# A change to a kernel

A Trainium2 kernel in raw Bass. Each change is traced through the code before it is run; then its result is given, and at the end why.

## The inputs

From the reference program:

~~~python
kernel_name = 'mk_gnn_preln_d2_gnn_r16_a24de4'
~~~

The reference program's inputs, by name, type and shape:

~~~text
x: float32 [6250, 256]
src: int32 [100000]
dst: int32 [100000]
L0_gnn_W0_self: float32 [256, 256]
L0_gnn_W0_neigh: float32 [256, 256]
L0_gnn_b0: float32 [256]
L0_gnn_W1_self: float32 [256, 256]
L0_gnn_W1_neigh: float32 [256, 256]
L0_gnn_b1: float32 [256]
L0_gnn_W2_self: float32 [256, 256]
L0_gnn_W2_neigh: float32 [256, 256]
L0_gnn_b2: float32 [256]
L1_gnn_Wq: float32 [256, 256]
L1_gnn_bq: float32 [256]
L1_gnn_Wk: float32 [256, 256]
L1_gnn_bk: float32 [256]
L1_gnn_Wv: float32 [256, 256]
L1_gnn_bv: float32 [256]
L1_gnn_Wo: float32 [256, 256]
L1_gnn_bo: float32 [256]
L1_gnn_W1: float32 [256, 512]
L1_gnn_b1: float32 [512]
L1_gnn_W2: float32 [512, 256]
L1_gnn_b2: float32 [256]
L1_gnn_bn1_g: float32 [256]
L1_gnn_bn1_b: float32 [256]
L1_gnn_bn2_g: float32 [256]
L1_gnn_bn2_b: float32 [256]
~~~

## The kernel

This version passes the check below. Parts that the changes do not touch are left out, as marked.

~~~python
from contextlib import ExitStack
import concourse.bass as bass
from concourse import mybir
P = 128
ALU = mybir.AluOpType
ACT = mybir.ActivationFunctionType
AX = mybir.AxisListType
F32 = mybir.dt.float32
BF16 = mybir.dt.bfloat16
I32 = mybir.dt.int32
BIG = 1.0e30
EPS = 1e-5
SLOPE = 0.2
HEADS = 8
BJ = 4
BE = P * BJ
SLOTS = 7
AHEAD = 4
CHUNKS = 14
def gnn_kernel(nc, x, src, dst, sage_w, sage_b, Wq, bq, Wk, bk, Wv, bv, Wo, bo, W1, b1, W2, b2,
               bn1_g, bn1_b, bn2_g, bn2_b, out):
    N, D = x.shape
    E = src.shape[0]
    DF = W1.shape[1]
    C = D // HEADS
    KD, KF = D // P, DF // P
    NT = -(-N // P)
    NP = NT * P
    NL = N - (NT - 1) * P
    NB = -(-E // BE)
    EP = NB * BE
    VS = D + HEADS
    AUX = 2 * HEADS + 1
    CB = NB // CHUNKS
    CE = CB * BE
    CP = CHUNKS * HEADS
    COLS = NB * BJ
    BT = 4
    BN = BT * P
    BATCHES = NT // BT
    GO = 7
    ROUNDS = NB // SLOTS
    assert NB % SLOTS == 0 and NB % CHUNKS == 0 and KD == 2 and CP <= P
# ... lines 44 to 50 stand in the diff
    vs_table = dram("vs_table", (NP, VS))
    v_edges = dram("v_edges", (NB, P, BJ * D))
    dst_ext = dram("dst_ext", (1, EP + 2), I32)
    src_ext = dram("src_ext", (1, EP), I32)
    with ExitStack() as ctx:
        def sb(name, shape, dt=F32):
            return ctx.enter_context(nc.sbuf_tensor(name, shape, dt))
        def ps(name, shape):
            return ctx.enter_context(nc.psum_tensor(name, shape, F32))
        def sem(name):
            return ctx.enter_context(nc.semaphore(name))
        hN_words, ring_words = NT * D, SLOTS * BJ * VS
        T = CE + 2
        arena_words = 4 * T + T // 2 + 2 * COLS * HEADS
        arena = sb("arena", [P, arena_words])
        o_late = 2 * T
        h_nodes = arena[:, 0:hN_words].rearrange("p (t d) -> p t d", d=D)
        o_ring = hN_words
        ring = arena[:, o_ring:o_ring + ring_words].rearrange("p (s w) -> p s w", w=VS)
        o_w = o_ring + ring_words
        w_sage = arena[:, o_w:o_w + 3 * 2 * KD * D].rearrange("p (l k d) -> p l k d", l=3, k=2 * KD)
        o_q = o_w + 3 * 2 * KD * D
        w_qkv = arena[:, o_q:o_q + KD * 3 * D].rearrange("p (k d) -> p k d", k=KD)
        x_rows_o = o_q + KD * 3 * D
        dst_b = arena[:, 0:SLOTS * BE].bitcast(I32).rearrange("p (s e) -> p s e", e=BE)
        alpha_t = arena[0:CP, 0:CE]
        fwd_t = arena[0:CP, T:T + CE]
        bwd_t = arena[0:CP, 2 * T:2 * T + CE]
        dst_t = arena[0:CP, 3 * T:4 * T].bitcast(I32)
        keep_t = arena[0:CP, 4 * T:4 * T + T // 2].bitcast(BF16)
        alpha_k = arena[:, T:T + COLS * HEADS].rearrange("p (k q) -> p k q", q=CP)
        max_e = arena[:, 2 * T:2 * T + COLS * HEADS].rearrange("p (k h) -> p k h", h=HEADS)
        o_se = 4 * T + T // 2
        s_src = arena[:, o_se:o_se + COLS * HEADS].rearrange("p (k h) -> p k h", h=HEADS)
        s_dst = arena[:, o_se + COLS * HEADS:o_se + 2 * COLS * HEADS].rearrange("p (k h) -> p k h", h=HEADS)
        aux_e = arena[:, 0:COLS * AUX].rearrange("p (k a) -> p k a", a=AUX)
        assert COLS * AUX <= 2 * T and x_rows_o + 7 * D <= o_se and ring_words <= 2 * COLS * HEADS
        h_cols = arena[:, o_late:o_late + hN_words].rearrange("p (t f n) -> p t f n", f=KD, n=P)
        v_ring = arena[:, o_se:o_se + SLOTS * BJ * (D + AUX)].rearrange("p (s w) -> p s w", w=D + AUX)
        o_f1 = o_late + hN_words
        f1 = arena[:, o_f1:o_f1 + 2 * KF * BN].rearrange("p (i m n) -> p i m n", i=2, m=KF)
        sums = arena[:, COLS * AUX:COLS * AUX + D + AUX]
        assert o_f1 + 2 * KF * BN <= o_se and COLS * AUX + D + AUX <= o_late
        o_late_w = o_se + SLOTS * BJ * (D + AUX)
        w_o = arena[:, o_late_w:o_late_w + KD * D].rearrange("p (k d) -> p k d", k=KD)
        w_1 = arena[:, o_late_w + KD * D:o_late_w + KD * (D + DF)].rearrange("p (k d) -> p k d", k=KD)
        w_2 = arena[:, o_late_w + KD * (D + DF):o_late_w + KD * (D + DF) + KF * D].rearrange("p (k d) -> p k d", k=KF)
        assert o_late_w + KD * (D + DF) + KF * D <= arena_words
        b_sage = sb("b_sage", [1, 3, D])
        b_qkv = arena[:, x_rows_o:x_rows_o + 3 * D]
        hln = arena[:, x_rows_o + 3 * D:x_rows_o + 4 * D]
        lhs_q = arena[:, x_rows_o + 4 * D:x_rows_o + 5 * D].rearrange("p (k n) -> p k n", n=P)
        cols = sb("cols", [P, 5 * KD + KF + KD])
        ident = sb("ident", [P, P])
# ... lines 105 to 110 left out
        zero_r = sb("zero_r", [P, D + AUX], BF16)
        ones_row = sb("ones_row", [1, P])
        src_e = sb("src_e", [P, COLS + SLOTS * BJ], I32)
        dst_i = sb("dst_i", [P, COLS], I32)
        dst_e = sb("dst_e", [P, COLS])
        idx = sb("idx", [P, 2, SLOTS * BJ], I32)
        onehot = sb("onehot", [P, BJ, P])
# ... lines 118 to 125 stand in the diff
        qk = sb("qk", [P, 2 * D])
        vs_tile = sb("vs_tile", [P, VS])
        small = sb("small", [P, 64])
        bn6 = sb("bn6", [P, KD, NT, 6])
        bn2 = sb("bn2", [P, NT, 2])
        rstd = sb("rstd", [P, NT])
        shift = sb("shift", [P, NT])
        crow = tiles3[0:1, 0:6 * CP].rearrange("a (k q) -> a k q", k=6)
        ccol = sb("ccol", [P, 8])
        banks = ps("banks", [P, 8, 512])
        agg, dense, dense2, aux_ps = (banks[:, i, :] for i in (0, 2, 3, 4))
        tp, tp_q = (banks[:, i, :].rearrange("p (k n) -> p k n", n=P) for i in (1, 5))
        qk_ps = banks[:, 6, :]
# ... lines 139 to 143 left out
        def col(name, k):
            return cols[:, col_of[name][0] + k:col_of[name][0] + k + 1]
        const_in = sem("const_in")
        ext_in = sem("ext_in")
        edges_in = sem("edges_in")
        pads_made = sem("pads_made")
        passed = sem("passed")
# ... lines 151 to 157 stand in the diff
                eng.wait_ge(semaphore, value)
        def first_and_rest(eng, n, body):
            body(0)
            with eng.Fori(1, n) as t:
                body(t)
        def pipeline(eng, n, depth, step):
            for t in range(depth):
                step(t)
            with eng.Fori(depth, n) as t:
# ... lines 167 to 169 left out
        def there(t):
            return not isinstance(t, int) or 0 <= t < NT
# ... lines 172 to 178 left out
        for i, (w, b) in enumerate(((Wq, bq), (Wk, bk), (Wv, bv))):
            setup_dmas.append((w_qkv[:, :, i * D:(i + 1) * D], w.rearrange("(k p) n -> p k n", p=P)))
            setup_dmas.append((b_qkv[:, i * D:(i + 1) * D], b.rearrange("(a d) -> a d", a=1).broadcast_to([P, D])))
        for name, (at, k, v) in col_of.items():
            for i in range(k):
                setup_dmas.append((cols[:, at + i:at + i + 1], v[i * P:(i + 1) * P].rearrange("(p a) -> p a", a=1)))
        CONSTS = 16 * len(setup_dmas)
        def setup_sync(sp):
            sp.dma_start(dst_ext[0:1, 1:1 + E].rearrange("a (r c) -> (a r) c", r=32),
# ... lines 188 to 210 stand in the diff
            pool.iota(node_id[:], [[P, NT]], 0, 1, allow_small_or_imprecise_dtypes=True).then_inc(consts_made, 1)
            pool.memset(zero_l[:], 0.0).then_inc(consts_made, 1)
            pool.memset(zero_r[:], 0.0).then_inc(consts_made, 1)
# ... lines 214 to 225 stand in the diff
                step[0] += 1
# ... lines 227 to 300 stand in the diff
                     turned=NT, lhs_made=NT, out_done=NT, h_made=NT, stored=16 * NT, landed=16 * BJ * ROUNDS)
        W = {n: sem(n) for n in TOTAL if n != "landed"}
        landed = [sem(f"landed{s}") for s in range(SLOTS)]
        x_in = sem("x_in")
        x1_stats = sem("x1_stats")
        def since(name, w, v):
            return v + w * TOTAL[name]
        def gathers(pool, w, table, width, may_fill):
            IR = SLOTS * BJ
            def stage_indices(first, half):
                pool.tensor_copy(idx[:, half, :], src_e[:, bass.ds(first, IR)]).then_inc(W["staged"], 1)
# ... lines 312 to 314 left out
            def rounds(i2):
                for half in range(2):
                    i = i2 * 2 + half
                    pool.wait_ge(W["staged"], since("staged", w, i + 1))
                    for s in range(SLOTS):
                        may_fill(i, s)
                        apart(pool)
                        for j in range(BJ):
                            k = s * BJ + j
                            pool.indirect_dma_start(ring[:, k, 0:width], None, table,
                                                    bass.IndirectOffsetOnAxis(idx[:, half, k:k + 1], 0)).then_inc(landed[s], 16)
                    stage_indices((i + 1) * IR, 1 - half)
            first_and_rest(pool, ROUNDS // 2, rounds)
        def pairs_of(eng, i):
            return eng.value_load(need[0:1, bass.ds(i, 1)], min_val=0, max_val=BJ * (NB + NT + 1))
        def relay(sp, w):
            sp.sem_inc(W["slots_free"], AHEAD)
            with sp.Fori(0, ROUNDS) as i:
                for s in range(SLOTS):
                    sp.wait_ge(W["onehot_used"], since("onehot_used", w, pairs_of(sp, i * SLOTS + s + AHEAD)))
# ... lines 335 to 337 left out
        def span(eng, t):
            b0 = eng.value_load(tile_block[0:1, bass.ds(t, 1)], min_val=0, max_val=NB - 1)
            b1 = eng.value_load(tile_block[0:1, bass.ds(t + 1, 1)], min_val=0, max_val=NB - 1)
            return b0, b1
        def base_and_span(dve, w, t):
            b0, b1 = span(dve, t)
            if w > 0 or not isinstance(t, int) or t > 0:
                dve.wait_ge(W["onehot_made"], since("onehot_made", w, (b0 + t) * BJ))
            dve.tensor_scalar(iota_t[:], iota_n[:], tile_base[:, bass.ds(t, 1)], None, ALU.add).then_inc(W["base_moved"], 1)
            return b0, b1
        def onehots(dve, w, t, b0, b1, behind_first=None):
            dve.wait_ge(W["base_moved"], since("base_moved", min(w, 3), t + 1))
            apart(dve)
            def of_block(b):
                for j in range(BJ):
                    dve.wait_ge(W["onehot_used"], since("onehot_used", w, (b + t) * BJ + j + 1))
                    dve.tensor_scalar(onehot[:, j, :], iota_t[:], dst_e[:, bass.ds(b * BJ + j, 1)], None,
                                      ALU.is_equal).then_inc(W["onehot_made"], 1)
            if behind_first is None:
                with dve.Fori(b0, b1 + 1) as b:
                    of_block(b)
            else:
                of_block(b0)
                behind_first()
                with dve.If(b0 < b1):
# ... lines 363 to 369 stand in the diff
            gathers(pool, l, tables[l], D, may_fill)
        def sage_sync(sp, l):
# ... lines 372 to 380 stand in the diff
                b0, b1 = span(pe, t)
                wait(pe, W["mean_made"], since("mean_made", l, t))
                pe.matmul(agg[:, 0:D + 1], zero_l[:], zero_r[:, 0:D + 1], start=True, stop=False)
                with pe.Fori(b0, b1 + 1) as b:
                    pe.wait_ge(W["rows_ready"], since("rows_ready", l, b + 1))
                    for j in range(BJ):
                        pe.wait_ge(W["onehot_made"], since("onehot_made", l, (b + t) * BJ + j + 1))
                        pe.matmul(agg[:, 0:D + 1], onehot[:, j, :], ring[:, (b % SLOTS) * BJ + j, 0:D + 1],
                                  start=False, stop=False).then_inc(W["onehot_used"], 1)
                pe.matmul(agg[:, 0:D + 1], zero_l[:], zero_r[:, 0:D + 1], start=False, stop=True).then_inc(W["agg_done"], 1)
            def turn(t):
                wait(pe, W["lhs_made"], since("lhs_made", l, t))
                pe.wait_ge(W["self_made"], since("self_made", l, t + 1))
                for k in range(KD):
                    pe.transpose(tp[:, KD + k, :], h_self[:, k * P:(k + 1) * P], ident[:])
                pe.wait_ge(W["mean_made"], since("mean_made", l, t + 1))
                for k in range(KD):
                    last = pe.transpose(tp[:, k, :], mean[:, k * P:(k + 1) * P], ident[:])
                last.then_inc(W["turned"], 1)
            def products(t):
                wait(pe, W["h_made"], since("h_made", l, t))
                pe.matmul(dense[:, 0:D], ones_row[:], b_sage[0:1, l, :], start=True, stop=False)
# ... lines 403 to 425 left out
        def sage_vector(dve, l):
            def means(t):
                dve.wait_ge(W["agg_done"], since("agg_done", l, t + 1))
                dve.tensor_scalar(small[:, 0:1], agg[:, D:D + 1], 1.0, None, ALU.max).then_inc(W["deg"], 1)
                dve.wait_ge(W["deg"], since("deg", l, 2 * t + 1))
                dve.reciprocal(small[:, 1:2], small[:, 0:1]).then_inc(W["deg"], 1)
                dve.wait_ge(W["deg"], since("deg", l, 2 * t + 2))
                wait(dve, W["turned"], since("turned", l, t))
                dve.tensor_scalar(mean[:], agg[:, 0:D], small[:, 1:2], None, ALU.mult).then_inc(W["mean_made"], 1)
            def residual(t):
                dve.wait_ge(x_in, 16 * t + 16)
                dve.wait_ge(W["out_done"], since("out_done", l, t + 1))
                dve.tensor_tensor(h_nodes[:, t, :], dense[:, 0:D], x_tile[:], ALU.add).then_inc(W["h_made"], 1)
                dve.wait_ge(W["h_made"], since("h_made", l, t + 1))
                apart(dve)
                dve.bn_stats(stats6, h_nodes[:, t, :]).then_inc(x1_stats, 1)
                dve.wait_ge(x1_stats, 2 * t + 1)
                apart(dve)
                dve.bn_aggr(mean_var, stats6).then_inc(x1_stats, 1)
                dve.wait_ge(x1_stats, 2 * t + 2)
                dve.tensor_scalar(var_eps, mean_var[:, 1:2], EPS, None, ALU.add).then_inc(Q["var"], 1)
# ... lines 447 to 466 left out
        def sage_scalar(act, l):
            to = (tables[l + 1].rearrange("(t p) d -> t p d", p=P) if l < 2 else x1_dram)
            def own_rows(t):
                wait(act, W["turned"], since("turned", l, t))
                act.activation(h_self[:], h_nodes[:, t, :], ACT.Copy).then_inc(W["self_made"], 1)
# ... lines 472 to 475 left out
            def store(t):
                act.wait_ge(W["h_made"], since("h_made", l, t + 1))
                act.dma_start(to[t], h_nodes[:, t, :]).then_inc(W["stored"], 16)
            def step(t):
                own_rows(t)
                take_turned(t)
                act.wait_ge(W["out_done"], since("out_done", l, t + 1))
                apart(act)
                act.activation(h_nodes[:, t, :], dense[:, 0:D], ACT.Relu).then_inc(W["h_made"], 1)
# ... lines 485 to 491 stand in the diff
            def last_layer_step(t):
                if there(t - 6):
                    values_out_scalar(act, t - 6)
                if there(t - 1):
                    own_rows(t - 1)
                if there(t - 4):
                    norm_scalar(act, t - 4)
# ... lines 499 to 512 left out
        Q = {n: sem(f"q_{n}") for n in ("var", "sqrt", "fold", "h_made", "turned", "lhs_made", "out_done",
                                        "taken", "step", "s_made", "hln_out", "vs_out")}
        stats6, mean_var, var_eps, root, scale1, shift1 = (
            small[:, a:b] for a, b in ((40, 46), (46, 48), (48, 49), (49, 50), (50, 51), (51, 52)))
        def norm_fold_vector(dve, t):
# ... lines 518 to 520 left out
            dve.reciprocal(scale1, root).then_inc(Q["fold"], 1)
            dve.wait_ge(Q["fold"], 2 * t + 1)
            dve.scalar_tensor_tensor(shift1, mean_var[:, 0:1], -1.0, scale1, ALU.mult, ALU.mult).then_inc(Q["fold"], 1)
            dve.wait_ge(Q["fold"], 2 * t + 2)
            apart(dve)
        def norm_scalar(act, t):
            wait(act, Q["turned"], t)
            wait(act, Q["hln_out"], 16 * t)
            act.wait_ge(Q["fold"], 2 * t + 2)
            apart(act)
            act.activation(hln, h_nodes[:, t, :], ACT.Relu, bias=shift1, scale=scale1).then_inc(Q["h_made"], 1)
            act.wait_ge(Q["h_made"], t + 1)
            act.dma_start(hln_dram[t], hln).then_inc(Q["hln_out"], 16)
        def turn_normed_tensor(pe, t):
            pe.wait_ge(Q["h_made"], t + 1)
            wait(pe, Q["lhs_made"], t)
            for k in range(KD):
                last = pe.transpose(tp_q[:, k, :], hln[:, k * P:(k + 1) * P], ident[:])
# ... lines 539 to 556 left out
        def project_vector(dve, t):
            dve.wait_ge(Q["out_done"], t + 1)
            dve.tensor_tensor(qk[:], qk_ps, b_qkv[:, 0:2 * D], ALU.add).then_inc(Q["step"], 1)
            wait(dve, Q["vs_out"], 16 * t)
            dve.tensor_tensor(vs_tile[:, 0:D], dense2[:, 0:D], b_qkv[:, 2 * D:3 * D], ALU.add).then_inc(Q["taken"], 1)
            dve.wait_ge(Q["step"], t * 4 + 1)
            dve.tensor_tensor(qk[:, 0:D], qk[:, 0:D], qk[:, D:2 * D], ALU.mult).then_inc(Q["step"], 1)
            dve.wait_ge(Q["step"], t * 4 + 2)
            dve.tensor_reduce(small[:, 8:8 + HEADS], qk[:, 0:D].rearrange("p (h c) -> p h c", h=HEADS), AX.X,
                              ALU.add).then_inc(Q["step"], 1)
            dve.wait_ge(Q["step"], t * 4 + 3)
            dve.tensor_scalar(s_node[:, t, :], small[:, 8:8 + HEADS], float(C) ** -0.5, None, ALU.mult).then_inc(Q["step"], 1)
# ... lines 569 to 571 left out
        A = {n: sem(f"a_{n}") for n in ("s_taken", "zeroed", "sd_added",
                                        "node_made", "dst_ready")}
        a_stored = [sem(f"a_stored{s}") for s in range(SLOTS)]
        sp_in = [sem(f"sp_in{s}") for s in range(SLOTS)]
        VS_DONE = 16 * NT
        def gather_values_gpsimd(pool):
            pool.wait_ge(Q["vs_out"], VS_DONE)
            def may_fill(i, s):
                wait(pool, a_stored[s], i * 16)
                pool.wait_ge(A["s_taken"], i * SLOTS + s + 1)
            gathers(pool, 3, vs_table, VS, may_fill)
        dst_loaded, scan_step = sem("dst_loaded"), sem("scan_step")
        same, ends = ccol[0:CP, 3:4], (ccol[0:CP, 6:7], ccol[0:CP, 7:8])
        def scan_marks_sync(sp):
# ... lines 586 to 588 left out
            sp.wait_ge(W["stored"], since("stored", 2, 16 * NT))
            for c in range(CHUNKS):
                sp.dma_start(dst_t[c * HEADS:(c + 1) * HEADS, 0:T],
                             dst_ext[0:1, c * CE:c * CE + T].broadcast_to([HEADS, T])).then_inc(dst_loaded, 16)
            sp.dma_start(dst_i[:].rearrange("p (b j) -> p b j", j=BJ),
                         dst_ext[0:1, 0:EP].rearrange("a (b p j) -> (a p) b j", p=P, j=BJ)).then_inc(dst_loaded, 16)
        def scan_marks_vector(dve):
            def link(step, ins):
                ins.then_inc(scan_step, 1)
                dve.wait_ge(scan_step, step)
# ... lines 599 to 605 left out
        def gather_values_sync(sp):
            def one_round(i):
                for s in range(SLOTS):
                    b = i * SLOTS + s
                    sp.wait_ge(W["onehot_used"], since("onehot_used", 3, pairs_of(sp, b)))
                    sp.dma_start(dst_b[:, s, :], dst_ext[0:1, bass.ds(b * BE + 1, BE)].broadcast_to([P, BE])).then_inc(sp_in[s], 16)
# ... lines 612 to 615 left out
            sp.wait_ge(sp_in[SLOTS - 1], ROUNDS * 16)
            sp.sem_inc(A["dst_ready"], 1)
        def gather_values_scalar(act):
            act.sem_inc(A["s_taken"], SLOTS)
# ... lines 620 to 626 left out
        def gather_values_vector(dve):
# ... lines 628 to 630 left out
            with dve.Fori(0, NT) as t:
                b0, b1 = span(dve, t)
                dve.tensor_copy(small[:, 16:17], node_id[:, bass.ds(t, 1)]).then_inc(A["node_made"], 1)
# ... lines 634 to 640 left out
                def add(b):
                    dve.wait_ge(W["onehot_used"], since("onehot_used", 3, (b + t) * BJ + 2 * BJ))
                    at_b = s_dst[:, bass.ds(b * BJ, BJ), :].rearrange("p k h -> p (k h)")
                    dve.tensor_tensor(at_b, at_b, aux_ps[:, 0:BJ * HEADS], ALU.add).then_inc(A["sd_added"], 1)
# ... lines 645 to 663 left out
        B = {n: sem(f"b_{n}") for n in ("step", "turned", "taken", "alpha", "scan", "row", "rowps",
# ... lines 665 to 668 left out
        def softmax_tensor(pe):
# ... lines 670 to 676 left out
            for d in range(2):
# ... lines 678 to 682 left out
                pe.matmul(dense2[0:CP, 0:1], crow[0:1, 5, :], ones_row[0:1, 0:1], start=True, stop=True).then_inc(B["colps"], 1)
# ... lines 684 to 690 left out
        def softmax_scalar(act):
# ... lines 692 to 695 left out
            for g in range(BG):
                act.wait_ge(B["back"], g + 1)
                to = max_e.rearrange("p (c k) h -> p k c h", c=CHUNKS)[:, g * BJ:(g + 1) * BJ]
                act.activation(to, turn_bank(g)[:, :, 0:CP].rearrange("p j (c h) -> p j c h", h=HEADS), ACT.Copy).then_inc(B["back_taken"], 1)
# ... lines 700 to 703 left out
        def softmax_vector(dve):
            steps = [0]
            def link(ins):
                steps[0] += 1
                ins.then_inc(B["step"], 1)
                dve.wait_ge(B["step"], steps[0])
            dve.wait_ge(A["sd_added"], NB + NT)
            dve.wait_ge(A["s_taken"], SLOTS + NB)
# ... lines 712 to 720 left out
            for d in range(2):
# ... lines 722 to 730 left out
                dve.tensor_tensor(ccol[0:CP, 1:2], in_edge, same, ALU.add).then_inc(B["scan"], 1)
# ... lines 732 to 736 left out
                to, of = (slice(1, CP), slice(0, CP - 1)) if d == 0 else (slice(0, CP - 1), slice(1, CP))
# ... lines 738 to 753 left out
            dve.tensor_tensor(own, own, aux_e[:, :, 2 * HEADS:AUX].broadcast_to([P, COLS, HEADS]),
                              ALU.mult).then_inc(B["aux_made"], 1)
        C2 = {n: sem(f"c_{n}") for n in ("aux_there", "rows_ready", "agg_done", "agg_taken", "step", "attn_made", "v_in", "hln_in",
                                         "turned", "lhs_made", "out_done", "h_made", "stats")}
        late_in = sem("late_in")
        def weigh_sync(sp):
            sp.wait_ge(B["exps"], 2)
            for to, of in ((w_o, Wo), (w_1, W1), (w_2, W2)):
                sp.dma_start(to, of.rearrange("(k p) n -> p k n", p=P)).then_inc(late_in, 16)
# ... lines 763 to 768 left out
        def weigh_gpsimd(pool):
            pool.wait_ge(B["aux_made"], 1)
            with pool.Fori(0, ROUNDS) as i:
                for s in range(SLOTS):
# ... lines 773 to 778 left out
                    pool.tensor_tensor(v, v, w.broadcast_to([P, BJ, HEADS, C]), ALU.mult).then_inc(C2["rows_ready"], 1)
# ... lines 780 to 813 left out
        def weigh_vector(dve):
# ... lines 815 to 821 left out
            def attention(t):
                dve.wait_ge(C2["agg_taken"], t + 1)
                dve.tensor_scalar(own, sums[:, D + HEADS:D + 2 * HEADS], sums[:, D + 2 * HEADS:D + AUX], 1.0,
                                  ALU.subtract, ALU.add).then_inc(step, 1)
                dve.wait_ge(step, t * STEPS + 1)
                dve.tensor_tensor(den, sums[:, D:D + HEADS], own, ALU.add).then_inc(step, 1)
                dve.wait_ge(C2["v_in"], 16 * t + 16)
                dve.tensor_tensor(heads(x_tile[:]), heads(x_tile[:]), spread(own), ALU.mult).then_inc(step, 1)
                dve.wait_ge(step, t * STEPS + 2)
                dve.reciprocal(den, den).then_inc(step, 1)
                dve.wait_ge(step, t * STEPS + 4)
                dve.tensor_tensor(x_tile[:], x_tile[:], sums[:, 0:D], ALU.add).then_inc(step, 1)
                dve.wait_ge(step, t * STEPS + 5)
                wait(dve, C2["turned"], t)
                dve.tensor_tensor(heads(mean[:]), heads(x_tile[:]), spread(den), ALU.mult).then_inc(C2["attn_made"], 1)
# ... lines 837 to 847 left out
        def tile_stats(dve, t, done):
            nodes = NL if isinstance(t, int) and t == NT - 1 else P
            for f in range(KD):
                dve.bn_stats(bn6[:, f, t, :], h_cols[:, t, f, 0:nodes]).then_inc(done, 1)
        def weigh_scalar(act):
            def step(t):
                if there(t):
                    wait(act, C2["attn_made"], t)
                    act.dma_start(x_tile[:], vs_table.rearrange("(t p) d -> t p d", p=P)[t, :, 0:D]).then_inc(C2["v_in"], 16)
# ... lines 857 to 863 left out
                if there(t - 2):
                    act.wait_ge(C2["out_done"], t - 1)
                    apart(act)
                    for f in range(KD):
                        act.activation(h_cols[:, t - 2, f, :], dense[:, f * P:(f + 1) * P], ACT.Identity,
                                       bias=col("bo", f)).then_inc(C2["h_made"], 1)
            pipeline(act, NT, 2, step)
        F = {n: sem(f"f_{n}") for n in ("step", "var", "root", "hb_made", "f1_done", "f1_taken", "z_done", "z_made",
                                        "stats2", "x1_in", "zs_made", "turned", "o_made", "o_out")}
        scale, bias, var = (lambda f, i=i: small[:, 32 + 8 * f + i:33 + 8 * f + i] for i in (3, 4, 2))
        FOLD_STEPS = 5 * KD
        def fold_norm(dve, w, gname, bname):
            n = w * FOLD_STEPS
            for f in range(KD):
                mv = small[:, 32 + 8 * f:34 + 8 * f]
                dve.bn_aggr(mv, bn6[:, f, :, :].rearrange("p t s -> p (t s)")).then_inc(F["step"], 1)
                n += 1
                dve.wait_ge(F["step"], n)
                dve.tensor_scalar(var(f), mv[:, 1:2], EPS, None, ALU.add).then_inc(F["var"], 1)
# ... lines 883 to 891 left out
        def roots(act, w):
            act.wait_ge(F["var"], KD * (w + 1))
            for f in range(KD):
                act.activation(var(f), var(f), ACT.Sqrt).then_inc(F["root"], 1)
# ... lines 896 to 903 left out
        def feed_forward_vector(dve):
            dve.wait_ge(C2["stats"], KD * NT)
            fold_norm(dve, 0, "g1", "b1n")
            def norm(i):
                for f in range(KD):
                    dve.tensor_scalar(batch(i, f), batch(i, f), scale(f), bias(f), ALU.mult, ALU.add).then_inc(F["hb_made"], 1)
# ... lines 910 to 912 left out
            def residual(i):
                for f in range(KD):
                    dve.wait_ge(F["z_done"], i * KD + f + 1)
                    apart(dve)
                    dve.scalar_tensor_tensor(batch(i, f), tiles_of(banks[:, 4 + f, :], i), col("b2", f), batch(i, f),
                                             ALU.add, ALU.add).then_inc(F["z_made"], 1)
# ... lines 919 to 928 left out
            dve.sem_inc(F["step"], 1)
            dve.wait_ge(F["x1_in"], 16 * NT // GO)
            for g in range(NT // GO):
                dve.wait_ge(F["turned"], g + 1)
                x1_g = h_nodes[:, g * GO:(g + 1) * GO, :].rearrange("p t d -> p (t d)")
                dve.tensor_tensor(x1_g, x1_g, turned_bank(g)[:, 0:GO * D], ALU.add).then_inc(F["o_made"], 1)
        def turned_bank(g):
            return banks[:, g % 2 * 4:g % 2 * 4 + 4, :].rearrange("p k n -> p (k n)")
        def feed_forward_tensor(pe):
            def first(i, half):
                for m in range(KF):
                    wait(pe, F["f1_taken"], KF * (i - 1) + m + 1)
                    for k in range(KD):
                        if m == 0:
                            pe.wait_ge(F["hb_made"], i * KD + k + 1)
                        last = pe.matmul(banks[:, m, 0:nodes_of(i)], w_1[:, k, m * P:(m + 1) * P], batch(i, k),
                                         start=k == 0, stop=k == KD - 1)
                    last.then_inc(F["f1_done"], 1)
            def second(i, half):
                for f in range(KD):
                    wait(pe, F["z_made"], KD * (i - 1) + f + 1)
                    for m in range(KF):
                        if f == 0:
                            pe.wait_ge(F["f1_taken"], i * KF + m + 1)
                        last = pe.matmul(banks[:, 4 + f, 0:nodes_of(i)], w_2[:, m, f * P:(f + 1) * P],
                                         f1[:, half, m, 0:nodes_of(i)], start=m == 0, stop=m == KF - 1)
                    last.then_inc(F["z_done"], 1)
            def two(i2):
                for half in range(2):
                    i = i2 * 2 + half
                    first(i, half)
                    if not (isinstance(i, int) and i == 0):
# ... lines 961 to 965 left out
            for g in range(NT // GO):
# ... lines 967 to 971 left out
                for t in range(GO):
                    for f in range(KD):
                        at = t * D + f * P
                        last = pe.transpose(turned_bank(g)[:, at:at + P], h_cols[:, g * GO + t, f, :], ident[:])
                last.then_inc(F["turned"], 1)
        def feed_forward_scalar(act):
            roots(act, 0)
            def take(i, half):
                for m in range(KF):
# ... lines 981 to 983 left out
                    act.activation(f1[:, half, m, 0:nodes_of(i)], banks[:, m, 0:nodes_of(i)], ACT.Relu,
                                   bias=col("b1", m)).then_inc(F["f1_taken"], 1)
# ... lines 986 to 992 left out
            for g in range(NT // GO):
                for f in range(KD):
                    of = h_cols[:, g * GO:(g + 1) * GO, f, :]
                    act.activation(of, of, ACT.Identity, bias=bias(f), scale=scale(f)).then_inc(F["zs_made"], 1)
        def feed_forward_sync(sp):
            sp.wait_ge(C2["rows_ready"], NB)
            sp.wait_ge(C2["aux_there"], NB)
            for g in range(NT // GO):
                gs = slice(g * GO, (g + 1) * GO)
                sp.dma_start(h_nodes[:, gs, :], x1_dram.rearrange("t p d -> p t d")[:, gs, :]).then_inc(F["x1_in"], 16)
            out_t = out[0:(NT - 1) * P, :].rearrange("(t p) d -> p t d", p=P)
            for g in range(NT // GO):
                sp.wait_ge(F["o_made"], g + 1)
                g1 = min((g + 1) * GO, NT - 1)
                sp.dma_start(out_t[:, g * GO:g1, :], h_nodes[:, g * GO:g1, :]).then_inc(F["o_out"], 16)
            sp.dma_start(out[(NT - 1) * P:N, :], h_nodes[0:NL, NT - 1, :]).then_inc(F["o_out"], 16)
            sp.wait_ge(F["o_out"], 16 * (NT // GO + 1))
# ... lines 1010 to 1016 stand in the diff
            gather_values_sync(sp)
            weigh_sync(sp)
# ... lines 1019 to 1025 stand in the diff
            gather_values_scalar(act)
            softmax_scalar(act)
            weigh_scalar(act)
            feed_forward_scalar(act)
        @block.vector
# ... lines 1031 to 1036 stand in the diff
            gather_values_vector(dve)
            softmax_vector(dve)
            weigh_vector(dve)
            feed_forward_vector(dve)
        @block.tensor
        def _(pe):
            for l in range(3):
# ... lines 1044 to 1076 left out
~~~

## The check

Each version is built for the chip and then run in the instruction-level simulator with its race detector on. The run must end, and the outputs must be finite and agree with the reference within bounds. A version can fail by a data race, a semaphore race, a deadlock, NaN or inf, wrong values, a read of memory that it has not written, or a refusal by the build. The simulator fills memory that was never written with NaN and refuses most reads of bytes that still belong to an earlier tile.

## Change 1, to the kernel above

~~~diff
--- before.py
+++ after.py
@@ -44,7 +44,6 @@
     assert NT % GO == 0 and BATCHES % 2 == 0 and NT - BATCHES * BT == 1
     def dram(name, shape, dt=F32):
         return nc.dram_tensor(name, shape, dt, kind="Internal").ap()
-    x_pad = dram("x_pad", (NT, P, D))
     tables = [dram(f"h_table{i}", (NP, D)) for i in range(3)]
     x1_dram = dram("x1_dram", (NT, P, D))
     hln_dram = dram("hln_dram", (NT, P, D))
@@ -118,8 +117,12 @@
         s_node = sb("s_node", [P, NT, HEADS])
         tile_block = sb("tile_block", [1, NT + 1], I32)
         need = sb("need", [1, NB + SLOTS], I32)
-        n_row = NT + 1 + NB + SLOTS
-        row_f = arena[0:1, hN_words - n_row:hN_words]
+        NI = NB + SLOTS
+        blocks_c = arena[:, o_se:o_se + NI]
+        cmp_c = arena[:, o_se + NI:o_se + 2 * NI]
+        starts_c, count_c, ones_c = (arena[:, o_se + 2 * NI + i:o_se + 2 * NI + i + 1] for i in range(3))
+        need_f = arena[0:1, o_se + 3 * NI:o_se + 4 * NI]
+        pads = arena[0:1, o_se + 4 * NI:o_se + 4 * NI + 3 * BE].bitcast(I32).rearrange("a (i e) -> a i e", e=BE)
         tiles3 = sb("tiles3", [P, 3 * D])
         mean, h_self, x_tile = (tiles3[:, i * D:(i + 1) * D] for i in range(3))
         lhs = sb("lhs", [P, 2 * KD, P])
@@ -151,7 +154,7 @@
         consts_made = sem("consts_made")
         ident_made = sem("ident_made")
         walk_made = sem("walk_made")
-        WALK = 9
+        walk_turned = sem("walk_turned")
         block = ctx.enter_context(nc.Block())
         def wait(eng, semaphore, value):
             if not isinstance(value, int) or value > 0:
@@ -188,23 +191,23 @@
                          dst.rearrange("(r c) -> r c", r=32)).then_inc(ext_in, 16)
             sp.dma_start(src_ext[0:1, 0:E].rearrange("a (r c) -> (a r) c", r=32),
                          src.rearrange("(r c) -> r c", r=32)).then_inc(ext_in, 16)
+            norm_x_sync(sp)
             sp.wait_ge(pads_made, 3)
-            sp.dma_start(dst_ext[0:1, 0:1], dst_b[0:1, 1, 0:1]).then_inc(ext_in, 16)
-            sp.dma_start(dst_ext[0:1, 1 + EP:2 + EP], dst_b[0:1, 1, 0:1]).then_inc(ext_in, 16)
-            sp.dma_start(dst_ext[0:1, 1 + E:1 + EP], dst_b[0:1, 0, 0:EP - E]).then_inc(ext_in, 16)
-            sp.dma_start(src_ext[0:1, E:EP], dst_b[0:1, 2, 0:EP - E]).then_inc(ext_in, 16)
+            sp.dma_start(dst_ext[0:1, 0:1], pads[:, 1, 0:1]).then_inc(ext_in, 16)
+            sp.dma_start(dst_ext[0:1, 1 + EP:2 + EP], pads[:, 1, 0:1]).then_inc(ext_in, 16)
+            sp.dma_start(dst_ext[0:1, 1 + E:1 + EP], pads[:, 0, 0:EP - E]).then_inc(ext_in, 16)
+            sp.dma_start(src_ext[0:1, E:EP], pads[:, 2, 0:EP - E]).then_inc(ext_in, 16)
             sp.wait_ge(ext_in, 16 * 6)
             sp.dma_start(dst_i[:].rearrange("p (b j) -> p b j", j=BJ),
                          dst_ext[0:1, 1:1 + EP].rearrange("a (b p j) -> (a p) b j", p=P, j=BJ)).then_inc(edges_in, 16)
             sp.dma_start(src_e[:, 0:COLS].rearrange("p (b j) -> p b j", j=BJ),
                          src_ext[0:1, :].rearrange("a (b p j) -> (a p) b j", p=P, j=BJ)).then_inc(edges_in, 16)
-        def setup_scalar(act):
             for to, of in setup_dmas:
-                act.dma_start(to, of).then_inc(const_in, 16)
+                sp.dma_start(to, of).then_inc(const_in, 16)
         def setup_gpsimd(pool):
-            pool.memset(dst_b[0:1, 0, :], NP).then_inc(pads_made, 1)
-            pool.memset(dst_b[0:1, 1, :], -1).then_inc(pads_made, 1)
-            pool.memset(dst_b[0:1, 2, :], 0).then_inc(pads_made, 1)
+            pool.memset(pads[:, 0, :], NP).then_inc(pads_made, 1)
+            pool.memset(pads[:, 1, :], -1).then_inc(pads_made, 1)
+            pool.memset(pads[:, 2, :], 0).then_inc(pads_made, 1)
             pool.iota(iota_n[:], [[1, P]], 0, 0, allow_small_or_imprecise_dtypes=True).then_inc(consts_made, 1)
             pool.iota(part[:], [[0, 1]], 0, 1, allow_small_or_imprecise_dtypes=True).then_inc(consts_made, 1)
             pool.iota(tile_base[:], [[P, NT]], 0, 0, allow_small_or_imprecise_dtypes=True).then_inc(consts_made, 1)
@@ -214,12 +217,15 @@
             pool.memset(src_e[:, COLS:], 0).then_inc(consts_made, 1)
             pool.memset(ones_row[:], 1.0).then_inc(consts_made, 1)
             pool.memset(ring[:, :, D:D + 1], 1.0).then_inc(consts_made, 1)
-            pool.iota(row_f[0:1, 0:NT + 1], [[P, NT + 1]], 0, 0, allow_small_or_imprecise_dtypes=True).then_inc(consts_made, 1)
-            pool.iota(row_f[0:1, NT + 1:], [[1, NB + SLOTS]], -SLOTS, 0, allow_small_or_imprecise_dtypes=True).then_inc(consts_made, 1)
-        NCONST = 11
+            pool.memset(ones_c, 1.0).then_inc(consts_made, 1)
+            pool.iota(starts_c, [[0, 1]], 0, P, allow_small_or_imprecise_dtypes=True).then_inc(consts_made, 1)
+            pool.iota(blocks_c, [[1, NI]], -SLOTS, 0, allow_small_or_imprecise_dtypes=True).then_inc(consts_made, 1)
+        NCONST = 12
         def setup_vector(dve):
             dve.wait_ge(consts_made, NCONST)
             dve.tensor_scalar(ident[:], iota_n[:], part[:, 0:1], None, ALU.is_equal).then_inc(ident_made, 1)
+        def walk_tables_vector(dve):
+            TC = NT + 1
             dve.wait_ge(edges_in, 32)
             step = [0]
             def link(ins):
@@ -227,74 +233,83 @@
                 ins.then_inc(walk_made, 1)
                 dve.wait_ge(walk_made, step[0])
             link(dve.tensor_copy(dst_e[:], dst_i[:]))
-            cmp = arena[0:1, 0:(NT + 1) * NB].rearrange("a (t b) -> a t b", b=NB)
-            firsts = dst_e[0:1, 0:COLS:BJ].rearrange("a (o b) -> a o b", o=1).broadcast_to([1, NT + 1, NB])
-            starts = row_f[0:1, 0:NT + 1].rearrange("a (t o) -> a t o", o=1).broadcast_to([1, NT + 1, NB])
-            link(dve.tensor_tensor(cmp, firsts, starts, ALU.is_lt))
-            cnt = small[0:1, 0:NT + 1]
-            link(dve.tensor_reduce(cnt, cmp, AX.X, ALU.add))
-            link(dve.tensor_scalar(cnt, cnt, -1.0, 0.0, ALU.add, ALU.max))
-            link(dve.tensor_copy(tile_block[:], cnt))
-            NI = NB + SLOTS
-            cmp2 = arena[0:1, 0:NI * NT].rearrange("a (b t) -> a b t", t=NT)
-            blocks_row = row_f[0:1, NT + 1:]
-            b_b = blocks_row.rearrange("a (b o) -> a b o", o=1).broadcast_to([1, NI, NT])
-            t_b = cnt[0:1, 0:NT].rearrange("a (o t) -> a o t", o=1).broadcast_to([1, NI, NT])
-            link(dve.tensor_tensor(cmp2, t_b, b_b, ALU.is_le))
-            cnt2 = arena[0:1, NI * NT:NI * NT + NI]
-            link(dve.tensor_reduce(cnt2, cmp2, AX.X, ALU.add))
-            link(dve.tensor_tensor(cnt2, cnt2, blocks_row, ALU.add))
-            link(dve.tensor_scalar(cnt2, cnt2, float(BJ), float(BJ), ALU.mult, ALU.add))
-            assert step[0] == WALK
-            dve.tensor_scalar(need[:], cnt2, float(BJ), None, ALU.max).then_inc(walk_made, 1)
-        WALKED = WALK + 1
-        ln_loaded = sem("ln_loaded")
+            dve.wait_ge(walk_turned, 1)
+            link(dve.tensor_scalar(cmp_c[0:TC, 0:NB], banks[0:TC, 7, 0:NB], starts_c[0:TC], None, ALU.is_lt))
+            link(dve.tensor_reduce(count_c[0:TC], cmp_c[0:TC, 0:NB], AX.X, ALU.add))
+            link(dve.tensor_scalar(count_c[0:TC], count_c[0:TC], -1.0, 0.0, ALU.add, ALU.max))
+            link(dve.tensor_scalar(cmp_c[0:NT], blocks_c[0:NT], count_c[0:NT], None, ALU.is_ge))
+            dve.wait_ge(walk_turned, 2)
+            link(dve.tensor_copy(tile_block[:], banks[0:1, 6, 0:TC]))
+            dve.wait_ge(walk_turned, 3)
+            link(dve.tensor_tensor(need_f, banks[0:1, 5, 0:NI], blocks_c[0:1], ALU.add))
+            link(dve.tensor_scalar(need_f, need_f, float(BJ), float(BJ), ALU.mult, ALU.add))
+            assert step[0] == WALKED - 1
+            dve.tensor_scalar(need[:], need_f, float(BJ), None, ALU.max).then_inc(walk_made, 1)
+        WALKED = 9
+        def walk_tables_tensor(pe):
+            TC = NT + 1
+            pe.wait_ge(consts_made, NCONST)
+            pe.wait_ge(ident_made, 1)
+            pe.wait_ge(walk_made, 1)
+            pe.matmul(banks[0:TC, 7, 0:NB], ones_row[0:1, 0:TC], dst_e[0:1, 0:COLS:BJ], start=True, stop=True).then_inc(walk_turned, 1)
+            pe.wait_ge(walk_made, 4)
+            pe.matmul(banks[0:1, 6, 0:TC], count_c[0:TC], ident[0:TC, 0:TC], start=True, stop=True).then_inc(walk_turned, 1)
+            pe.wait_ge(walk_made, 5)
+            pe.matmul(banks[0:1, 5, 0:NI], ones_c[0:NT], cmp_c[0:NT], start=True, stop=True).then_inc(walk_turned, 1)
+        ln_groups = [(t, min(t + 12, NT - 1)) for t in range(0, NT - 1, 12)]
+        ln_groups[-1] = (ln_groups[-1][0], NT)
+        ln_in = [sem(f"ln_in{g}") for g in range(len(ln_groups))]
         ln_stats = sem("ln_stats")
         ln_aggr = sem("ln_aggr")
         ln_var = sem("ln_var")
         ln_sqrt = sem("ln_sqrt")
         ln_fold = sem("ln_fold")
         ln_done = sem("ln_done")
-        x_padded = sem("x_padded")
         pad_zero = sem("pad_zero")
         stored0 = sem("stored0")
-        G = 7
+        x_tiles = x[0:(NT - 1) * P, :].rearrange("(t p) d -> p t d", p=P)
         def norm_x_sync(sp):
-            sp.wait_ge(walk_made, WALKED)
-            xt = x[0:(NT - 1) * P, :].rearrange("(t p) d -> p t d", p=P)
-            for g in range(0, NT - 1, 12):
-                sp.dma_start(h_nodes[:, g:g + 12, :], xt[:, g:g + 12, :]).then_inc(ln_loaded, 16)
+            for g, (t0, t1) in enumerate(ln_groups):
+                t1 = min(t1, NT - 1)
+                sp.dma_start(h_nodes[:, t0:t1, :], x_tiles[:, t0:t1, :]).then_inc(ln_in[g], 16)
             sp.wait_ge(pad_zero, 1)
-            sp.dma_start(h_nodes[0:NL, NT - 1, :], x[(NT - 1) * P:N, :]).then_inc(ln_loaded, 16)
-            sp.wait_ge(ln_loaded, 16 * ((NT - 1) // 12 + 1))
-            sp.dma_start(x_pad.rearrange("t p d -> p t d"), h_nodes[:, :, :]).then_inc(x_padded, 16)
-        def rstd_and_shift(dve, var_sem, sqrt_sem, fold_sem):
-            dve.tensor_scalar(rstd[:], bn2[:, :, 1], EPS, None, ALU.add).then_inc(var_sem, 1)
-            dve.wait_ge(sqrt_sem, 1)
-            dve.reciprocal(rstd[:], rstd[:]).then_inc(fold_sem, 1)
-            dve.wait_ge(fold_sem, 1)
-            dve.scalar_tensor_tensor(shift[:], bn2[:, :, 0], -1.0, rstd[:], ALU.mult, ALU.mult).then_inc(fold_sem, 1)
+            sp.dma_start(h_nodes[0:NL, NT - 1, :], x[(NT - 1) * P:N, :]).then_inc(ln_in[-1], 16)
         def norm_x_vector(dve):
-            dve.wait_ge(walk_made, WALKED)
             dve.memset(h_nodes[:, NT - 1, :], 0.0).then_inc(pad_zero, 1)
-            dve.wait_ge(ln_loaded, 16 * ((NT - 1) // 12 + 1))
-            with dve.Fori(0, NT) as t:
-                dve.bn_stats(bn6[:, 0, t, :], h_nodes[:, t, :]).then_inc(ln_stats, 1)
-            dve.wait_ge(ln_stats, NT)
-            for t in range(NT):
-                dve.bn_aggr(bn2[:, t, :], bn6[:, 0, t, :]).then_inc(ln_aggr, 1)
-            dve.wait_ge(ln_aggr, NT)
-            rstd_and_shift(dve, ln_var, ln_sqrt, ln_fold)
+            def fold(g):
+                t0, t1 = ln_groups[g]
+                dve.wait_ge(ln_sqrt, g + 1)
+                dve.reciprocal(rstd[:, t0:t1], rstd[:, t0:t1]).then_inc(ln_fold, 1)
+                dve.wait_ge(ln_fold, 2 * g + 1)
+                dve.scalar_tensor_tensor(shift[:, t0:t1], bn2[:, t0:t1, 0], -1.0, rstd[:, t0:t1],
+                                         ALU.mult, ALU.mult).then_inc(ln_fold, 1)
+            for g, (t0, t1) in enumerate(ln_groups):
+                dve.wait_ge(ln_in[g], 32 if t1 == NT else 16)
+                for t in range(t0, t1):
+                    dve.bn_stats(bn6[:, 0, t, :], h_nodes[:, t, :]).then_inc(ln_stats, 1)
+                dve.wait_ge(ln_stats, t1)
+                for t in range(t0, t1):
+                    dve.bn_aggr(bn2[:, t, :], bn6[:, 0, t, :]).then_inc(ln_aggr, 1)
+                dve.wait_ge(ln_aggr, t1)
+                dve.tensor_scalar(rstd[:, t0:t1], bn2[:, t0:t1, 1], EPS, None, ALU.add).then_inc(ln_var, 1)
+                if g:
+                    fold(g - 1)
+            fold(len(ln_groups) - 1)
         def norm_x_scalar(act):
-            act.wait_ge(ln_var, 1)
-            act.activation(rstd[:], rstd[:], ACT.Sqrt).then_inc(ln_sqrt, 1)
-            act.wait_ge(ln_fold, 2)
-            act.wait_ge(x_padded, 16)
-            with act.Fori(0, NT) as t:
-                act.activation(h_nodes[:, t, :], h_nodes[:, t, :], ACT.Relu,
-                               bias=shift[:, bass.ds(t, 1)], scale=rstd[:, bass.ds(t, 1)]).then_inc(ln_done, 1)
-                act.wait_ge(ln_done, t + 1)
-                act.dma_start(tables[0].rearrange("(t p) d -> t p d", p=P)[t], h_nodes[:, t, :]).then_inc(stored0, 16)
+            rows = tables[0].rearrange("(t p) d -> p t d", p=P)
+            for g in range(len(ln_groups) + 1):
+                if g < len(ln_groups):
+                    t0, t1 = ln_groups[g]
+                    act.wait_ge(ln_var, g + 1)
+                    act.activation(rstd[:, t0:t1], rstd[:, t0:t1], ACT.Sqrt).then_inc(ln_sqrt, 1)
+                if g:
+                    t0, t1 = ln_groups[g - 1]
+                    act.wait_ge(ln_fold, 2 * g)
+                    for t in range(t0, t1):
+                        act.activation(h_nodes[:, t, :], h_nodes[:, t, :], ACT.Relu, bias=shift[:, t:t + 1],
+                                       scale=rstd[:, t:t + 1]).then_inc(ln_done, 1)
+                    act.wait_ge(ln_done, t1)
+                    act.dma_start(rows[:, t0:t1, :], h_nodes[:, t0:t1, :]).then_inc(stored0, 16)
         PAIRS = NB + NT - 1
         TOTAL = dict(staged=ROUNDS + 1, slots_free=AHEAD + NB, rows_ready=NB, onehot_used=BJ * PAIRS,
                      onehot_made=BJ * PAIRS, base_moved=NT, agg_done=NT, deg=2 * NT, mean_made=NT, self_made=NT,
@@ -363,7 +378,7 @@
                     with dve.Fori(b0 + 1, b1 + 1) as b:
                         of_block(b)
         def sage_gpsimd(pool, l):
-            pool.wait_ge(*((stored0, 16 * NT) if l == 0 else (W["stored"], l * TOTAL["stored"])))
+            pool.wait_ge(*((stored0, 16 * len(ln_groups)) if l == 0 else (W["stored"], l * TOTAL["stored"])))
             pool.wait_ge(consts_made, NCONST)
             def may_fill(i, s):
                 pool.wait_ge(W["slots_free"], since("slots_free", l, i * SLOTS + s + 1))
@@ -372,9 +387,8 @@
             relay(sp, l)
         def sage_tensor(pe, l):
             if l == 0:
+                walk_tables_tensor(pe)
                 pe.wait_ge(walk_made, WALKED)
-                pe.wait_ge(ident_made, 1)
-                pe.wait_ge(consts_made, NCONST)
                 pe.wait_ge(const_in, CONSTS)
                 pe.sem_inc(W["onehot_used"], BJ)
             def sums(t):
@@ -485,7 +499,10 @@
                 store(t)
             def x_load(t):
                 wait(act, W["h_made"], since("h_made", l, t))
-                act.dma_start(x_tile[:], x_pad[t]).then_inc(x_in, 16)
+                if isinstance(t, int) and t == NT - 1:
+                    act.dma_start(x_tile[0:NL, :], x[(NT - 1) * P:N, :]).then_inc(x_in, 16)
+                else:
+                    act.dma_start(x_tile[:], x[0:(NT - 1) * P, :].rearrange("(t p) d -> t p d", p=P)[t]).then_inc(x_in, 16)
             def root_of(t):
                 act.wait_ge(Q["var"], t + 1)
                 act.activation(root, var_eps, ACT.Sqrt).then_inc(Q["sqrt"], 1)
@@ -1010,7 +1027,7 @@
         @block.sync
         def _(sp):
             setup_sync(sp)
-            norm_x_sync(sp)
+            sp.wait_ge(walk_made, WALKED)
             for l in range(3):
                 sage_sync(sp, l)
             scan_marks_sync(sp)
@@ -1019,7 +1036,6 @@
             feed_forward_sync(sp)
         @block.scalar
         def _(act):
-            setup_scalar(act)
             norm_x_scalar(act)
             for l in range(3):
                 sage_scalar(act, l)
@@ -1031,6 +1047,7 @@
         def _(dve):
             setup_vector(dve)
             norm_x_vector(dve)
+            walk_tables_vector(dve)
             for l in range(3):
                 sage_vector(dve, l)
             scan_marks_vector(dve)
~~~

### Trace

1. Hunks in order.
- `x_pad` dropped (DRAM).
- `row_f` replaced by `blocks_c`, `cmp_c`, `starts_c`, `count_c`, `ones_c`, `need_f`, `pads`, all in `arena` from `o_se`.
- `walk_turned` added.
- SP setup: `norm_x_sync` moved in front of the pad writes, `pads` for `dst_b`, and the constant DMAs moved from ACT to SP.
- Pool: two iotas out; one memset and two iotas in; `NCONST` 12.
- Walk split over DVE and PE, using PSUM banks 7, 6, 5; `WALKED` 9.
- Norm split into `ln_groups`, with `ln_in[g]`; `stored0` counts groups.
- `sage_gpsimd` threshold, `sage_tensor` waits, `x_load` source and call order altered.

2. Sizes. `NT % 7 == 0`, even `BATCHES` and `NT - BATCHES * BT == 1` admit NT = 49 (BATCHES 12); this value serves as the example. D = 256. Groups are (0,12), (12,24), (24,36), (36,48), the last becoming (36,49). For a block count such as NB = 196, NI = 203.

3. Does the scratch at `o_se` cover live bytes? The early residents end within `x_rows_o + 7 * D <= o_se`, so nodes, ring and early weights lie below. The scratch takes 4·203 + 1536 = 2348 words. From `o_se` there are `2 * COLS * HEADS` = 12544 words. `starts_c`, `count_c`, `ones_c` sit at 2·NI, +1, +2, clear of `need_f` at 3·NI; `pads` begins at 4·NI. No overlap inside. The later tenants `s_src`, `s_dst` and `v_ring` belong to phases after layer 2, behind PE and SP waits on `walk_made` 9.

4. Pads. Pool writes `pads[:, 0..2, :]` as NP, -1, 0, then SP waits `pads_made` 3 and reads the same rows as before. `ext_in` reaches 2 + 4 = 6 DMAs, 96, matching `16 * 6`. The edge loads follow. SP reaches that wait only after `pad_zero`, which DVE gives after `consts_made` 12. Pool depends on nothing from SP there, so no cycle.

5. `consts_made`: iota_n, part, tile_base, node_id, zero_l, zero_r, `src_e` tail, ones_row, ring column are nine; the three new ones give 12. `starts_c` is 128·p, `blocks_c` is -7, -6, … on every partition, `ones_c` is 1.

6. Walk, DVE and PE. DVE step 1 writes `dst_e`. PE waits `walk_made` 1 and broadcasts `dst_e[0:1, 0:COLS:BJ]` through `ones_row[0:1, 0:TC]`: K = 1, M = 50, 196 columns, 784 bytes of bank 7. Is the integer preserved? It is one fp32 product with 1.0 accumulated in fp32; no sum rounds it.
DVE waits `walk_turned` 1. Steps 2 to 4 give first < 128·t, the sum over blocks, then minus one floored at 0: the old `cnt`, now one value per partition. Step 5 forms block >= count, the old `t_b <= b_b`, on 49 partitions by 203 columns.

7. PE waits `walk_made` 4 and forms countᵀ times the 50 by 50 identity in bank 6; then waits 5 and forms onesᵀ times `cmp_c` in bank 5, the old reduction over t. Each uses start and stop alone. DVE step 6 waits `walk_turned` 2, step 7 waits 3, step 8 scales, and the final instruction makes 9. The assert is 8 == 9 - 1.
Can a bank collide? PE may write bank 5 while DVE reads bank 6; the Trainium skill's PSUM page makes the hazard per bank and quadrant, so these are apart. Bank 7 is read before count 4 allows the next product. Later users of banks 5 to 7 on PE follow its wait for 9.

8. Operand rules. Step 2 has one PSUM input and a pointer scalar in SBUF; step 7 has one PSUM and one SBUF tensor. The PSUM page allows at most one PSUM tensor input to VectorE. All operands start at partition 0, so no cross-quadrant pair arises. `need` is read on SP, which waits `walk_made` 9; `tile_block` is completed at linked step 6 on DVE, and PE waits 9.

9. Norm loads. SP fills groups with +16 each; group 3 loads tiles 36 to 47 and, after `pad_zero`, adds the partial tile to `ln_in[3]`. DVE waits 16, 16, 16, 32. Since each wait is the full total of its semaphore, no partial completion can satisfy it. DVE stats count to 12, 24, 36, 49, agreeing with `ln_stats` and `ln_aggr` thresholds.

10. DVE/ACT handshake. DVE: var0; var1, fold0; var2, fold1; var3, fold2; fold3. ACT: sqrt0; sqrt1, relu0; sqrt2, relu1; sqrt3, relu2; relu3. fold0 waits `ln_sqrt` 1, already possible after var0. relu0 waits `ln_fold` 2; the last, g = 4, waits 8, given by fold3. No circular wait. ACT normalises tiles 0–11 while DVE reads later groups: disjoint. Each table store waits `ln_done` t1 on the ACT instructions themselves, and ends `stored0` at 64 = 16·4.

11. Layer 0 later overwrites `h_nodes` with `dense`. Could the table store still be reading? That write waits `out_done`, behind gathered rows, behind Pool's `stored0` 64. Closed.

12. Lost transitive order: formerly the table store lay behind `walk_made`, hence behind `edges_in`. Now `stored0` can reach 64 before `src_e` is loaded. Who orders Pool's `tensor_copy(idx..., src_e...)`? The gather DMAs in `rounds` wait `slots_free`, which SP raises after walk 9, but the first staging call is in lines left out (312 to 314). Whether a wait on `edges_in` stands there is not printed; this stays an open risk, not a finding.

13. Constants. Same list, same `CONSTS`; PE still waits `const_in` in full before its first product. ACT and DVE uses of `cols`, `b_qkv` come after PE results. The move to SP puts these loads behind SP's waits on `pad_zero`, `pads_made` and `ext_in`.

14. `x_load`. Tile 48 takes only NL rows; rows NL.. of `x_tile` keep tile 47's finite values. These pad rows go to pad nodes only: statistics use `0:nodes`, the output takes `0:NL`, and pad edges carry source 0 and destination NP. Any contribution through zero onehots is finite.
Would a register index reach 48 in the 48-tile view? If the call offset is at least one, the loop's last index is at most 47 and tile 48 arrives as a static integer. An `x_load(t)` ahead of `own_rows(t - 1)` would wait on `h_made` t, which depends on that later `own_rows`; the exact call is left out, so the offset is inferred only.

15. Semaphores: two dropped, five added; the printed sets stay well below 256. No SBUF allocation grows.

16. Weighing: the printed counts, banks and handshakes all close, and no fault is established. The riskiest new access is Pool's first staging read of `src_e`, whose deciding lines are left out; next is the last tile's `x_load`. Among the printed accesses, the scratch at `o_se` is riskiest and is closed by `x_rows_o + 7 * D <= o_se` with the `walk_made` waits. The forecast is a pass.

Verdict before the run: it passes the check (chance of passing: 73 in 100).

### Result

The version failed with a data race.

~~~text
RaceCondition: Single-core race (core 0)
READ(src_e) without proper synchronization with prior op WRITE(src_e) that updates edges_in to 32, but this READ only waited on edges_in >= 0. The prior op is SDMA packets on HWDGE queue of SP (qSPDynamicHW) engines 0,1,2,3,4,5,6,7,8,9,10,11,12,13,14,15 (#12 on engine 0).
Prior Instruction I-67 :  SP DMACopy out=[dt.int32@src_e_set:[[812, 128], [4, 196], [1, 4]]] in=[dt.int32@src_ext_set:[[4, 128], [512, 196], [1, 4]]] queue=qSPDynamicHW mode=Copy oob_is_err=True cce_op=AluOpType.bypass single_packet=False ant_dge_precooked=True  update:S[edges_in]+=16
Current Instruction I-6641 :  PL TensorCopy wait:S[consts_made]>=12 out=[dt.int32@idx_set:[[56, 128], [1, 28]]] in=[dt.int32@src_e_set:[[812, 128], [1, 28]]]  update:S[staged]++1
~~~

## Trying a fix

Step 12 left this fault open: I-6641 copies `src_e` into `idx` behind `consts_made` 12 only, while I-67 raises `edges_in` to 32. Pool needs its own `edges_in` wait before `gathers`; the full 32 also covers the order of the two loads.

~~~diff
--- before.py
+++ after.py
@@ -381,4 +381,5 @@
             pool.wait_ge(*((stored0, 16 * len(ln_groups)) if l == 0 else (W["stored"], l * TOTAL["stored"])))
             pool.wait_ge(consts_made, NCONST)
+            pool.wait_ge(edges_in, 32)
             def may_fill(i, s):
                 pool.wait_ge(W["slots_free"], since("slots_free", l, i * SLOTS + s + 1))
~~~

Both edge loads add 16 to `edges_in`, so 32 means that each has landed before Pool stages its first indices, and later staging follows in Pool's order. SP's loads need only `pads_made` and `pad_zero`, both reachable from Pool's finished setup, so the new wait closes no cycle. What remains is a fault hidden behind this one, most likely at the last tile's `x_load`, whose call stands in left-out lines. A pass is likely. Chance of passing: 83 in 100.

The patched version passed the check.

The run confirms that the wait closes the reported race and that no second fault shows; the patched version was not run on a chip. It cures the fault and gives up only an early first staging. "Behind `consts_made` 12 only" is false: `stored0` is waited for too, though it does not order the load. "Need only `pads_made` and `pad_zero`" is false: `sp.wait_ge(ext_in, 16 * 6)` also precedes the edge loads.

## Why change 1 failed

The rule is that a read of what a DMA on another engine's queue wrote must be ordered, by a wait of the reading engine or through a chain of waits, behind an increment that follows the write. Before the change, `sp.wait_ge(walk_made, WALKED)` and its twin on DVE put the loads before `stored0`.

A run on a chip could go wrong too. The Trainium skill's DMA page says that only the full increment shows landed data, so `idx` could hold stale words and the gathers fetch wrong rows. How often that would happen was not measured.

The trace in hindsight. Step 12 reached the real pair, then left it as "an open risk, not a finding", and step 16 forecast a pass.

The printed code gave more than the step used. In the failing version `edges_in` is waited for in one printed place, `dve.wait_ge(edges_in, 32)` in the walk. The old chain through that walk already protected Pool's read, so no wait of Pool's own was needed before. The diff removes the chain and adds no such wait to the printed lines of `sage_gpsimd`. Step 16 ranked this read as the riskiest new access, but should have counted it as a likely race.

Step 13 is false on one point: PE does not wait for `const_in` before its first product, because `walk_tables_tensor(pe)` issues three before `pe.wait_ge(const_in, CONSTS)`. They read none of the constants that these DMAs load, so no fault follows.

The wait on `slots_free` protects only the gathers and later stagings: the first copy into `idx` must precede `rounds`, which at once waits for `staged` 1.

To carry over. When a change moves a phase ahead of a wait that later phases relied on through a chain of semaphores, list every reader of the data that wait guarded, on every engine, and find the wait, or the chain of waits, that each has left.
